# A change to a kernel

A Trainium2 kernel in Tile. Each change is traced through the code before it is run; then its result is given, and at the end why.

## The inputs

From the reference program:

~~~python
kernel_name = 'mk_adaln_ffn_d1_seqx_r4_e95f4a'
_drawn_inputs = setup_inputs
def setup_inputs(seed: int=0):
    np.random.seed(seed)
    _w = jnp.asarray
    def _rec_inputs():
        import jax
        import jax.numpy as jnp
        _rk = jax.random.key(seed)
        x = -7.109e-05 + 0.9999 * jax.random.normal(jax.random.fold_in(_rk, 1), (64, 64, 1024), jnp.float32)
        _lenS = 64 - jax.random.randint(jax.random.fold_in(_rk, 7), (64,), 0, max(1, 64 // 4) + 1, jnp.int32)
        _lenS2 = 64 - jax.random.randint(jax.random.fold_in(_rk, 8), (64,), 0, max(1, 64 // 4) + 1, jnp.int32)
        itok_B_0_15 = jax.random.randint(jax.random.fold_in(_rk, 11), (64,), 0, 16, jnp.int32)
        return (x, itok_B_0_15)
    x, itok_B_0_15 = _rec_inputs()
    def _L0_cond_setup():
        import jax, jax.numpy as jnp
        import numpy as np
        B, C, T = (64, 64, 1024)
        S, D = (16, 64)
        key = jax.random.key(seed)
        k1, k2, k3 = jax.random.split(key, 3)
        x = jax.random.normal(k1, (B, C, T), dtype=jnp.float32)
        condition = jax.random.randint(k2, (B,), 0, S, dtype=jnp.int64)
        bound = float(np.sqrt(6.0 / C))
        weights = jax.random.uniform(k3, (S, C, D), dtype=jnp.float32, minval=-bound, maxval=bound)
        return {'x': x, 'condition': condition, 'weights': weights}
    _L0_cond_all = _L0_cond_setup()
    _L0_cond_in = {k: v for k, v in _L0_cond_all.items() if k in ('weights',)}
    del _L0_cond_all
    def _L0_ffn_setup():
        import jax, jax.numpy as jnp
        import numpy as np
        BATCH, SEQ, D = (2, 512, 1024)
        K, TOPK, RANK = (64, 16, 16)
        ALPHA = 32.0
        SCALING = ALPHA / RANK
        key = jax.random.key(seed)
        k1, k2, k3, k4 = jax.random.split(key, 4)
        x = jax.random.normal(k1, (BATCH, SEQ, D), dtype=jnp.float32)
        A = jax.random.normal(k2, (K, RANK, D), dtype=jnp.float32) * 0.02
        B = jax.random.normal(k3, (K, D, RANK), dtype=jnp.float32) * 0.02
        Wr = jax.random.normal(k4, (K, D), dtype=jnp.float32) * 0.02
        return {'x': x, 'A': A, 'B': B, 'Wr': Wr}
    _L0_ffn_all = _L0_ffn_setup()
    _L0_ffn_in = {k: v for k, v in _L0_ffn_all.items() if k in ('A', 'B', 'Wr')}
    del _L0_ffn_all
    return {'x': x, 'itok_B_0_15': itok_B_0_15, 'L0_cond_weights': _L0_cond_in['weights'], 'L0_ffn_A': _L0_ffn_in['A'], 'L0_ffn_B': _L0_ffn_in['B'], 'L0_ffn_Wr': _L0_ffn_in['Wr']}
def setup_inputs(seed=0):
    import zlib
    import numpy as np
    out = dict(_drawn_inputs(seed))
    spreads = {}
    factors = {}
    for name, (base, spread) in spreads.items():
        noise = np.random.default_rng([zlib.crc32(name.encode()), seed]).standard_normal(out[name].shape)
        drawn = base * np.exp(spread * noise) if base else spread * noise
        out[name] = jnp.asarray(drawn.astype(out[name].dtype))
    for name, factor in factors.items():
        out[name] = (out[name] * factor).astype(out[name].dtype)
    return out
~~~

## The kernel

This version passes the check below.

~~~python
from contextlib import ExitStack
import concourse.bass as bass
import concourse.tile as tile
from concourse import mybir
from concourse.bass import ds, ts
from concourse.masks import make_identity
from concourse._compat import with_exitstack
F32 = mybir.dt.float32
I32 = mybir.dt.int32
AF = mybir.ActivationFunctionType
ALU = mybir.AluOpType
PSUM = bass.MemoryType.PSUM
P = 128
BANK = 512
TOPK = 16
SCALING = 2.0
TAKEN = -3.0e38
TPG = 4
@with_exitstack
def kernel_body(
    ctx: ExitStack,
    tc: tile.TileContext,
    x: bass.AP,
    cond: bass.AP,
    cw: bass.AP,
    a_t: bass.AP,
    b_t: bass.AP,
    wr_t: bass.AP,
    out: bass.AP,
):
    nc = tc.nc
    N, T = x.shape
    B = cond.shape[1]
    C, D = N // B, cw.shape[1]
    KR = a_t.shape[1]
    K = wr_t.shape[1]
    NT = N // P
    NG = NT // TPG
    HT = T // 2
    CH = HT // P
    HN = TPG * P // 2
    assert 2 * C == P and C == D and KR == T and HT == BANK and TOPK == 16
    assert 2 * K == P and NT % TPG == 0
    const = ctx.enter_context(tc.tile_pool(name="const", bufs=1))
    blocks = ctx.enter_context(tc.tile_pool(name="blocks", bufs=1))
    extra = ctx.enter_context(tc.tile_pool(name="extra", bufs=3))
    xp = ctx.enter_context(tc.tile_pool(name="xp", bufs=4))
    op = ctx.enter_context(tc.tile_pool(name="op", bufs=5))
    tmp = ctx.enter_context(tc.tile_pool(name="tmp", bufs=1))
    small = ctx.enter_context(tc.tile_pool(name="small", bufs=2))
    acc = ctx.enter_context(tc.tile_pool(name="acc", bufs=7, space=PSUM))
    ps_s = ctx.enter_context(tc.tile_pool(name="ps_s", bufs=1, space=PSUM))
    ctx.enter_context(tc.manual_schedule())
    def add(o, a, b):
        nc.vector.tensor_tensor(o, a, b, ALU.add)
    def sub(o, a, b):
        nc.vector.tensor_tensor(o, a, b, ALU.subtract)
    cond_b = const.tile([P, B], I32)
    nc.sync.dma_start(cond_b, cond.to_broadcast([P, B]))
    xs = {}
    def load_x(i: int):
        xs[i] = xp.tile([P, T], F32, tag="x", name=f"x_{i}")
        nc.sync.dma_start(xs[i], x[ts(i, P), :])
    def load_block(name, src, r, c):
        t = const.tile([P, CH, BANK], F32, name=name)
        nc.sync.dma_start(t, src[ts(r, HT), ts(c, BANK)].rearrange("(c p) k -> p c k", p=P))
        return t
    load_x(0)
    load_x(1)
    a11 = load_block("a11", a_t, 0, 0)
    load_x(2)
    load_x(3)
    row_i = const.tile([P, 1], I32)
    nc.gpsimd.iota(row_i, [[0, 1]], base=0, channel_multiplier=1)
    row = const.tile([P, 1], F32)
    nc.vector.tensor_copy(row[:C], row_i[:C])
    nc.vector.tensor_scalar(row[C:], row_i[C:], float(C), None, ALU.subtract)
    idx = const.tile([P, NT], I32)
    for j in range(2):
        h = slice(j * C, (j + 1) * C)
        nc.vector.tensor_scalar(
            idx[h],
            cond_b[h].rearrange("p (n j) -> p n j", j=2)[:, :, j],
            float(C),
            row[h],
            ALU.mult,
            ALU.add,
        )
    ident = const.tile([P, P], F32)
    make_identity(nc, ident)
    two_i = const.tile([P, K], F32)
    nc.vector.tensor_tensor(two_i, ident[:, 0:K], ident[:, K:P], ALU.add)
    ws = {}
    def gather(g: int):
        w_st = small.tile([P, TPG, D], F32, tag="w_st", name=f"w_st_{g}")
        for i in range(TPG):
            n = g * TPG + i
            nc.gpsimd.indirect_dma_start(
                out=w_st[:, i, :],
                out_offset=None,
                in_=cw,
                in_offset=bass.IndirectOffsetOnAxis(ap=idx[:, n : n + 1], axis=0),
            )
        ws[g] = w_st
    gather(0)
    wr_sb = const.tile([P, 2 * CH, K], F32)
    nc.sync.dma_start(wr_sb, wr_t.rearrange("(c p) k -> p c k", p=P))
    behind = const.tile([1, 1], F32)
    nc.sync.dma_start(behind, ws[0][0:1, 0, 0:1])
    a21 = load_block("a21", a_t, 0, 1)
    a22 = load_block("a22", a_t, 1, 1)
    a12 = load_block("a12", a_t, 1, 0)
    b12 = load_block("b12", b_t, 0, 1)
    b22 = load_block("b22", b_t, 1, 1)
    b11 = load_block("b11", b_t, 0, 0)
    b21 = load_block("b21", b_t, 1, 0)
    y, hb, yt = {}, {}, []
    for i in range(2):
        yt.append(blocks.tile([P, 2 * CH, HN], F32, name=f"y{i}"))
        for j in range(2):
            y[j, i] = yt[i][:, ts(j, CH), :]
            hb[i, j] = blocks.tile([P, CH, HN], F32, name=f"hb{i}{j}")
    gg = blocks.tile([P, TPG * P], F32, name="gg")
    def condition(g: int, i: int):
        xt = xs.pop(g * TPG + i)
        yp = [acc.tile([P, 2 * CH, D], F32, tag="acc", name=f"yp_{g}_{i}_{j}") for j in range(2)]
        for c in range(2 * CH):
            for j in range(2):
                r = slice(j * C, (j + 1) * C)
                for e in range(2):
                    nc.tensor.matmul(
                        yp[j][e * D : (e + 1) * D, c, :],
                        lhsT=xt[r, ds(c * P + e * D, D)],
                        rhs=ws[g][r, i, :],
                        start=True,
                        stop=True,
                    )
        for j in range(2):
            nc.scalar.copy(yt[i // 2][:, :, ds(i % 2 * P + j * D, D)], yp[j])
    def scores_t(g: int):
        st = ps_s.tile([P, 2, HN], F32, tag="s", name=f"st_{g}")
        for h in range(2):
            for c in range(2 * CH):
                e = slice((c % 2) * K, (c % 2 + 1) * K)
                nc.tensor.matmul(
                    st[e, h, :],
                    lhsT=wr_sb[:, c, :],
                    rhs=y[c // CH, h][:, c % CH, :],
                    start=(h == 0 and c < 2),
                    stop=(c >= 2 * CH - 2),
                    skip_group_check=True,
                )
        st_sb = tmp.tile([P, 2 * HN], F32, tag="st_sb", name=f"st_sb_{g}")
        nc.scalar.copy(st_sb, st.rearrange("p h n -> p (h n)"))
        return st_sb
    def scores(g: int, st_sb):
        sp = ps_s.tile([P, TPG, K], F32, tag="s", name=f"sp_{g}")
        for i in range(TPG):
            nc.tensor.matmul(
                sp[:, i, :], lhsT=st_sb[:, ts(i, P)], rhs=two_i, start=True, stop=True
            )
        return sp
    def route(g: int, sp, i: int):
        sc = small.tile([P, K], F32, tag="sc", name=f"sc_{g}_{i}")
        nc.vector.tensor_copy(sc, sp[:, i, :])
        top = small.tile([P, 16], F32, tag="top", name=f"top_{g}_{i}")
        left = small.tile([P, K], F32, tag="left", name=f"left_{g}_{i}")
        left2 = small.tile([P, K], F32, tag="left2", name=f"left2_{g}_{i}")
        nc.vector.max(top[:, 0:8], sc)
        neg = small.tile([P, 1], F32, tag="neg", name=f"neg_{g}_{i}")
        nc.vector.tensor_scalar(neg, top[:, 0:1], -1.0, None, ALU.mult)
        e = small.tile([P, K], F32, tag="e", name=f"e_{g}_{i}")
        nc.scalar.activation(e, sc, AF.Exp, bias=neg, scale=1.0)
        nc.vector.match_replace(
            out=left, in_to_replace=top[:, 0:8], in_values=sc, imm_value=TAKEN
        )
        nc.vector.max(top[:, 8:16], left)
        nc.vector.match_replace(
            out=left2, in_to_replace=top[:, 8:16], in_values=left, imm_value=TAKEN
        )
        gu = small.tile([P, K], F32, tag="gu", name=f"gu_{g}_{i}")
        total = small.tile([P, 1], F32, tag="total", name=f"total_{g}_{i}")
        nc.vector.scalar_tensor_tensor(
            gu, left2, TAKEN, e, ALU.is_le, ALU.mult, accum_out=total
        )
        inv = small.tile([P, 1], F32, tag="inv", name=f"inv_{g}_{i}")
        nc.vector.reciprocal(inv, total)
        g2 = small.tile([P, 2, K], F32, tag=f"g2_{i}", name=f"g2_{g}_{i}", bufs=1)
        nc.vector.tensor_scalar(
            g2,
            gu.unsqueeze(1).to_broadcast([P, 2, K]),
            inv,
            SCALING,
            ALU.mult,
            ALU.mult,
        )
        return g2
    def gates(g: int, g2s):
        gp = ps_s.tile([P, TPG, P], F32, tag="s", name=f"gp_{g}")
        for i in range(TPG):
            nc.tensor.transpose(gp[:, i, :], g2s[i].rearrange("p a k -> p (a k)"), ident)
        nc.scalar.copy(gg.rearrange("p (i n) -> p i n", n=P), gp)
    def y_sums():
        t3 = extra.tile([P, CH, HN], F32, tag="ex", name="t3")
        t2 = extra.tile([P, CH, HN], F32, tag="ex", name="t2")
        t4 = extra.tile([P, CH, HN], F32, tag="ex", name="t4")
        sub(t3, y[1, 1], y[0, 1])
        sub(y[0, 1], y[0, 1], y[0, 0])
        def rest():
            sub(t2, y[1, 1], y[0, 1])
            sub(t4, y[1, 0], t2)
        return {
            "p1": y[0, 0],
            "p2": y[1, 0],
            "p3": y[1, 1],
            "p4": t4,
            "p5": y[0, 1],
            "p6": t2,
            "p7": t3,
        }, rest
    def h_sums():
        s1 = extra.tile([P, CH, HN], F32, tag="ex", name="s1")
        s2 = extra.tile([P, CH, HN], F32, tag="ex", name="s2")
        s4 = extra.tile([P, CH, HN], F32, tag="ex", name="s4")
        l11, l12, l21, l22 = hb[0, 0], hb[1, 0], hb[0, 1], hb[1, 1]
        lo, hi = slice(0, CH // 2), slice(CH // 2, CH)
        add(s1[:, lo, :], l21[:, lo, :], l22[:, lo, :])
        sub(s2[:, lo, :], s1[:, lo, :], l11[:, lo, :])
        add(s1[:, hi, :], l21[:, hi, :], l22[:, hi, :])
        def rest():
            sub(s2[:, hi, :], s1[:, hi, :], l11[:, hi, :])
            sub(l21, l11, l21)
            sub(s4, l12, s2)
        return {"p1": l11, "p2": l12, "p3": s4, "p4": l22, "p5": s1, "p6": s2, "p7": l21}, rest
    def seven(name, mm, c11, c12, c21, c22, hooks=None, bx=None, p2_early=False):
        def hook(p):
            if hooks and p in hooks:
                hooks[p]()
        if bx is None:
            bx = acc.tile([P, BANK], F32, tag="acc", name=f"{name}_x")
            mm(bx, "p1", True)
        hook("p1")
        r1 = tmp.tile([P, BANK], F32, tag="r1", name=f"{name}_r1")
        nc.scalar.copy(r1, bx)
        by = acc.tile([P, BANK], F32, tag="acc", name=f"{name}_y")
        mm(by, "p6", True)
        hook("p6")
        a = tmp.tile([P, BANK], F32, tag="a", name=f"{name}_a")
        add(a, by, r1)
        bz = acc.tile([P, BANK], F32, tag="acc", name=f"{name}_z")
        mm(bz, "p5", True)
        hook("p5")
        b = tmp.tile([P, BANK], F32, tag="b", name=f"{name}_b")
        add(b, bz, a)
        bw = acc.tile([P, BANK], F32, tag="acc", name=f"{name}_w")
        mm(bw, "p7", True)
        hook("p7")
        if p2_early:
            mm(bx, "p2", False)
        c22(bw, b)
        hook("c22")
        mm(bz, "p3", False)
        hook("p3")
        c12(bz, a)
        mm(bw, "p4", False)
        hook("p4")
        c21(bw, a)
        if not p2_early:
            mm(bx, "p2", False)
        hook("p2")
        c11(bx)
    def experts_in(g: int, left, right, hooks=({}, {})):
        early = {}
        for q in range(CH // 2):
            def mm(bank, p, first, q=q):
                for s in range(2):
                    for c in range(CH):
                        nc.tensor.matmul(
                            bank[:, ts(s, HN)],
                            lhsT=left[p][:, c, ts(2 * q + s, P)],
                            rhs=right[p][:, c, :],
                            start=first and s == 0 and c == 0,
                            stop=c == CH - 1,
                            skip_group_check=True,
                        )
            def next_p1(mm=mm):
                early[1] = acc.tile([P, BANK], F32, tag="acc", name=f"h_{g}_1_x")
                mm(early[1], "p1", True, q=1)
            if "next" in hooks[q]:
                hooks[q]["next"].append(next_p1)
            def to(i, j):
                return hb[i, j][:, 2 * q : 2 * q + 2, :]
            def two(t):
                return t.rearrange("p (s n) -> p s n", s=2)
            def gate(o, v, j):
                nc.vector.tensor_tensor(
                    o, v, gg[:, ts(j, HN)].unsqueeze(1).to_broadcast([P, 2, HN]), ALU.mult
                )
            def part(i, j):
                def f(bank, t):
                    add(to(i, j), two(bank), two(t))
                    gate(to(i, j), to(i, j), j)
                return f
            seven(
                f"h_{g}_{q}",
                mm,
                lambda bank: gate(to(0, 0), two(bank), 0),
                part(0, 1),
                part(1, 0),
                part(1, 1),
                hooks[q],
                early.get(q),
                "next" in hooks[q],
            )
    def load_res(g: int, m: int):
        os = {}
        for i, j in ((1, 1), (0, 1), (1, 0), (0, 0)):
            n = g * TPG + 2 * i + m
            os[i, j] = op.tile([P, BANK], F32, tag="o", name=f"o_{g}_{m}_{i}{j}")
            nc.sync.dma_start(os[i, j], x[ts(n, P), ts(j, BANK)])
        return os
    def experts_out(g: int, m: int, left, right, os, hooks=None):
        def mm(bank, p, first):
            for c in range(CH):
                nc.tensor.matmul(
                    bank,
                    lhsT=left[p][:, c, ts(m, P)],
                    rhs=right[p][:, c, :],
                    start=first and c == 0,
                    stop=c == CH - 1,
                    skip_group_check=True,
                )
        def part(i, j):
            def f(bank, t=None):
                o = os[i, j]
                if t is not None:
                    add(o, o, t)
                add(o, bank, o)
                n = g * TPG + 2 * i + m
                nc.sync.dma_start(out[ts(n, P), ts(j, BANK)], o)
            return f
        seven(f"o_{g}_{m}", mm, part(0, 0), part(0, 1), part(1, 0), part(1, 1), hooks)
    s1 = const.tile([P, CH, BANK], F32, name="as1")
    s2 = const.tile([P, CH, BANK], F32, name="as2")
    s4 = const.tile([P, CH, BANK], F32, name="as4")
    al = {"p1": a11, "p2": a12, "p3": s4, "p4": a22, "p5": s1, "p6": s2, "p7": a21}
    t2 = const.tile([P, CH, BANK], F32, name="bt2")
    t3 = const.tile([P, CH, BANK], F32, name="bt3")
    t4 = const.tile([P, CH, BANK], F32, name="bt4")
    br = {"p1": b11, "p2": b21, "p3": b22, "p4": t4, "p5": b12, "p6": t2, "p7": t3}
    condition(0, 0)
    condition(0, 1)
    add(s1, a21, a22)
    sub(s2, s1, a11)
    right, next_p1, first_sp, g2s = {"p1": y[0, 0]}, [], [], []
    def scores_first():
        condition(0, 2)
        condition(0, 3)
        st_sb = scores_t(0)
        next_p1[0]()
        sums, rest = y_sums()
        rest()
        right.update(sums)
        first_sp.append(scores(0, st_sb))
        sub(a21, a11, a21)
        route_first()
        route_first()
    def route_first():
        g2s.append(route(0, first_sp[0], len(g2s)))
    def b_sums(*sums):
        def f():
            for o, a, b in sums:
                sub(o, a, b)
        return f
    first = (
        {
            "next": next_p1,
            "p1": scores_first,
            "p6": route_first,
            "p5": route_first,
            "p7": lambda: gates(0, g2s),
            "c22": lambda: sub(s4, a12, s2),
        },
        {
            "p6": b_sums((t3, b22, b12), (b12, b12, b11)),
            "p5": b_sums((t2, b22, b12)),
            "p7": b_sums((t4, b21, t2)),
        },
    )
    for g in range(NG):
        last = g + 1 == NG
        if not last:
            gather(g + 1)
            for i in range(TPG):
                load_x((g + 1) * TPG + i)
        os = load_res(g, 0)
        st = {}
        hooks = first if g == 0 else ({}, {})
        hooks[1]["p2"] = lambda: st.update(h=h_sums())
        experts_in(g, al, right, hooks)
        left, rest = st["h"]
        rest()
        def y_tile(i):
            return lambda: condition(g + 1, i)
        def turn():
            st["sp"] = scores(g + 1, st["st"])
            st["g2s"] = []
            routed()
        def routed():
            st["g2s"].append(route(g + 1, st["sp"], len(st["g2s"])))
        def y_first():
            gates(g + 1, st["g2s"])
            st["y"] = y_sums()
        if not last:
            condition(g + 1, 0)
            first_unit = {
                "p1": y_tile(1),
                "p6": y_tile(2),
                "p5": y_tile(3),
                "p7": lambda: st.update(st=scores_t(g + 1)),
                "p3": turn,
                "p4": routed,
            }
            second_unit = {"p1": routed, "p6": routed, "p3": y_first, "p4": lambda: st["y"][1]()}
        else:
            first_unit, second_unit = {}, {}
        experts_out(g, 0, left, br, os, first_unit)
        os = load_res(g, 1)
        experts_out(g, 1, left, br, os, second_unit)
        if not last:
            right = st["y"][0]
_OUT = (64, 64, 1024)
def kernel(x, itok_B_0_15, L0_cond_weights, L0_ffn_A, L0_ffn_B, L0_ffn_Wr):
    import numpy as np
    import concourse.bacc as bacc
    from concourse.bass_utils import run_bass_kernel_spmd
    B, C, T = x.shape
    K, R, _ = L0_ffn_A.shape
    laid = {
        "x": np.asarray(x).reshape(B * C, T),
        "cond": np.asarray(itok_B_0_15).reshape(1, B),
        "cw": np.asarray(L0_cond_weights).reshape(-1, L0_cond_weights.shape[2]),
        "a_t": np.asarray(L0_ffn_A).transpose(2, 1, 0).reshape(T, R * K),
        "b_t": np.asarray(L0_ffn_B).transpose(2, 0, 1).reshape(R * K, T),
        "wr_t": np.asarray(L0_ffn_Wr).T,
    }
    nc = bacc.Bacc("TRN2", target_bir_lowering=False, num_devices=1)
    arrays, args = {}, []
    for name, a in laid.items():
        a = np.ascontiguousarray(a)
        arrays[f"in_{name}_dram"] = a
        args.append(
            nc.dram_tensor(
                f"in_{name}_dram", a.shape, mybir.dt.from_np(a.dtype), kind="ExternalInput"
            ).ap()
        )
    out = nc.dram_tensor("out_dram", (B * C, T), F32, kind="ExternalOutput").ap()
    with tile.TileContext(nc) as tc:
        kernel_body(tc, *args, out)
    r = run_bass_kernel_spmd(nc, [arrays], core_ids=[0])
    return r.results[0]["out_dram"].reshape(_OUT)
~~~

## The check

Each version is built for the chip and then run in the instruction-level simulator with its race detector on. The run must end, and the outputs must be finite and agree with the reference within bounds. A version can fail by a data race, a semaphore race, a deadlock, NaN or inf, wrong values, a read of memory that it has not written, or a refusal by the build. The simulator fills memory that was never written with NaN and refuses most reads of bytes that still belong to an earlier tile. Tile gives a tile its slot at its first write; tiles of one tag take their slots in the order in which the code first writes them, while other ready work may be reordered; a deadlock over slots is found when the kernel is built.

## Change 1, to the kernel above

~~~diff
--- before.py
+++ after.py
@@ -45,12 +45,15 @@
     blocks = ctx.enter_context(tc.tile_pool(name="blocks", bufs=1))
     extra = ctx.enter_context(tc.tile_pool(name="extra", bufs=3))
     xp = ctx.enter_context(tc.tile_pool(name="xp", bufs=4))
-    op = ctx.enter_context(tc.tile_pool(name="op", bufs=5))
     tmp = ctx.enter_context(tc.tile_pool(name="tmp", bufs=1))
     small = ctx.enter_context(tc.tile_pool(name="small", bufs=2))
     acc = ctx.enter_context(tc.tile_pool(name="acc", bufs=7, space=PSUM))
     ps_s = ctx.enter_context(tc.tile_pool(name="ps_s", bufs=1, space=PSUM))
     ctx.enter_context(tc.manual_schedule())
+    first_group = ctx.enter_context(ExitStack())
+    bpool = first_group.enter_context(tc.tile_pool(name="bpool", bufs=1))
+    op = first_group.enter_context(tc.tile_pool(name="op", bufs=5))
+    bsum = first_group.enter_context(tc.tile_pool(name="bsum", bufs=3))
     def add(o, a, b):
         nc.vector.tensor_tensor(o, a, b, ALU.add)
     def sub(o, a, b):
@@ -61,8 +64,8 @@
     def load_x(i: int):
         xs[i] = xp.tile([P, T], F32, tag="x", name=f"x_{i}")
         nc.sync.dma_start(xs[i], x[ts(i, P), :])
-    def load_block(name, src, r, c):
-        t = const.tile([P, CH, BANK], F32, name=name)
+    def load_block(name, src, r, c, pool=const):
+        t = pool.tile([P, CH, BANK], F32, name=name)
         nc.sync.dma_start(t, src[ts(r, HT), ts(c, BANK)].rearrange("(c p) k -> p c k", p=P))
         return t
     load_x(0)
@@ -110,10 +113,10 @@
     a21 = load_block("a21", a_t, 0, 1)
     a22 = load_block("a22", a_t, 1, 1)
     a12 = load_block("a12", a_t, 1, 0)
-    b12 = load_block("b12", b_t, 0, 1)
-    b22 = load_block("b22", b_t, 1, 1)
-    b11 = load_block("b11", b_t, 0, 0)
-    b21 = load_block("b21", b_t, 1, 0)
+    b12 = load_block("b12", b_t, 0, 1, bpool)
+    b22 = load_block("b22", b_t, 1, 1, bpool)
+    b11 = load_block("b11", b_t, 0, 0, bpool)
+    b21 = load_block("b21", b_t, 1, 0, bpool)
     y, hb, yt = {}, {}, []
     for i in range(2):
         yt.append(blocks.tile([P, 2 * CH, HN], F32, name=f"y{i}"))
@@ -164,8 +167,8 @@
         sc = small.tile([P, K], F32, tag="sc", name=f"sc_{g}_{i}")
         nc.vector.tensor_copy(sc, sp[:, i, :])
         top = small.tile([P, 16], F32, tag="top", name=f"top_{g}_{i}")
-        left = small.tile([P, K], F32, tag="left", name=f"left_{g}_{i}")
-        left2 = small.tile([P, K], F32, tag="left2", name=f"left2_{g}_{i}")
+        left = small.tile([P, K], F32, tag="left", name=f"left_{g}_{i}", bufs=1)
+        left2 = small.tile([P, K], F32, tag="left2", name=f"left2_{g}_{i}", bufs=1)
         nc.vector.max(top[:, 0:8], sc)
         neg = small.tile([P, 1], F32, tag="neg", name=f"neg_{g}_{i}")
         nc.vector.tensor_scalar(neg, top[:, 0:1], -1.0, None, ALU.mult)
@@ -178,7 +181,7 @@
         nc.vector.match_replace(
             out=left2, in_to_replace=top[:, 8:16], in_values=left, imm_value=TAKEN
         )
-        gu = small.tile([P, K], F32, tag="gu", name=f"gu_{g}_{i}")
+        gu = small.tile([P, K], F32, tag="gu", name=f"gu_{g}_{i}", bufs=1)
         total = small.tile([P, 1], F32, tag="total", name=f"total_{g}_{i}")
         nc.vector.scalar_tensor_tensor(
             gu, left2, TAKEN, e, ALU.is_le, ALU.mult, accum_out=total
@@ -340,13 +343,175 @@
                 nc.sync.dma_start(out[ts(n, P), ts(j, BANK)], o)
             return f
         seven(f"o_{g}_{m}", mm, part(0, 0), part(0, 1), part(1, 0), part(1, 1), hooks)
+    HALF = BANK // 2
+    ORDER = ("p4", "p1", "p6", "p5", "p7", "p3", "p2")
+    LEAVES = ("p1", "p2", "p3", "p6", "p4", "p7", "p5")
+    leaf_b = {
+        (j, p): tc.dram_tile([P, 2, HALF], F32, name=f"b_{j}_{p}") for j in ORDER for p in LEAVES
+    }
+    def quads(t, w):
+        return [[t[:, 2 * i : 2 * i + 2, ts(j, w)] for j in range(2)] for i in range(2)]
+    def b_leaves(j, block):
+        (r11, r12), (r21, r22) = quads(block, HALF)
+        made = {}
+        def raw():
+            for p, t in (("p1", r11), ("p2", r21), ("p3", r22)):
+                nc.sync.dma_start(leaf_b[j, p], t)
+        def step(p, a, b):
+            def f():
+                made[p] = bsum.tile([P, 2, HALF], F32, tag="bs", name=f"bs_{j}_{p}")
+                sub(made[p], a() if callable(a) else a, b() if callable(b) else b)
+                nc.sync.dma_start(leaf_b[j, p], made[p])
+            return f
+        return [
+            raw,
+            step("p5", r12, r11),
+            step("p6", r22, lambda: made["p5"]),
+            step("p4", r21, lambda: made["p6"]),
+            step("p7", r22, r12),
+        ]
+    def leaf_sums(j, left):
+        l11, l21 = quads(left, P)[0]
+        l12, l22 = quads(left, P)[1]
+        s1 = lp.tile([P, 2, P], F32, tag="l1", name="ls1")
+        s2 = lp.tile([P, 2, P], F32, tag="l2", name="ls2")
+        s4 = lp.tile([P, 2, P], F32, tag="l4", name="ls4")
+        leaf = {"p1": l11, "p2": l12, "p3": s4, "p4": l22, "p5": s1, "p6": s2, "p7": l21}
+        def first():
+            add(s1, l21, l22)
+            sub(s2, s1, l11)
+        def second():
+            sub(l21, l11, l21)
+            sub(s4, l12, s2)
+        return leaf, first, second
+    stream = []
+    def order_of_use():
+        seq = []
+        for n in range(len(ORDER) + 1):
+            for p in LEAVES:
+                m = n - 1 if p in ("p3", "p4") else n
+                if 0 <= m < len(ORDER):
+                    seq.append((ORDER[m], p))
+        return seq
+    def fetch():
+        if to_fetch:
+            j, p = to_fetch.pop(0)
+            t = bp.tile([P, 2, HALF], F32, tag="b", name=f"bl_{j}_{p}")
+            nc.sync.dma_start(t, leaf_b[j, p])
+            stream.append(((j, p), t))
+    def load_res2(g: int):
+        os = {}
+        for i, j in ((1, 0), (0, 0), (1, 1), (0, 1)):
+            os[i, j] = rp.tile([P, 2, BANK], F32, tag="o", name=f"o_{g}_{i}{j}")
+            nc.sync.dma_start(
+                os[i, j],
+                x[ds((g * TPG + 2 * i) * P, 2 * P), ts(j, BANK)].rearrange("(s p) t -> p s t", p=P),
+            )
+        return os
+    def experts_out2(g: int, left, rest, os, sums4, hooks):
+        ms, banks, vals, leaf = {}, {}, {}, {}
+        leaf["p4"], _, second = sums4
+        held = {}
+        def store(i, j):
+            nc.sync.dma_start(
+                out[ds((g * TPG + 2 * i) * P, 2 * P), ts(j, BANK)].rearrange(
+                    "(s p) t -> p s t", p=P
+                ),
+                os[i, j],
+            )
+        def into(i, j, t):
+            add(os[i, j], os[i, j], t)
+        def gathered(j):
+            m = ms.pop(j)
+            if j == "p4":
+                into(1, 0, m)
+            elif j == "p1":
+                into(0, 0, m)
+                held["a"] = m
+            elif j == "p6":
+                add(held["a"], held["a"], m)
+            elif j == "p5":
+                add(m, m, held["a"])
+                held["u4"] = m
+                into(1, 1, m)
+            elif j == "p7":
+                into(1, 1, m)
+                store(1, 1)
+                add(held["a"], held["a"], m)
+                into(1, 0, held.pop("a"))
+                store(1, 0)
+            elif j == "p3":
+                into(0, 1, held.pop("u4"))
+                into(0, 1, m)
+                store(0, 1)
+            else:
+                into(0, 0, m)
+                store(0, 0)
+        def mm(bank, j, p, first):
+            key, t = stream.pop(0)
+            assert key == (j, p)
+            for c in range(2):
+                nc.tensor.matmul(
+                    bank,
+                    lhsT=leaf[j][p][:, c, :],
+                    rhs=t[:, c, :],
+                    start=first and c == 0,
+                    stop=c == 1,
+                    skip_group_check=True,
+                )
+            fetch()
+        def bank(j, n):
+            banks[j, n] = acc.tile([P, HALF], F32, tag="acc", name=f"l_{g}_{j}_{n}")
+            return banks[j, n]
+        def copied(j, n):
+            vals[j, n] = lt.tile([P, HALF], F32, tag=n, name=f"l_{n}")
+            nc.scalar.copy(vals[j, n], banks[j, "x"])
+        def third(j):
+            mm(banks[j, "x"], j, "p3", False)
+            nc.scalar.copy(ms[j][:, 0, HALF:], banks[j, "x"])
+        def fourth(j):
+            mm(banks[j, "w"], j, "p4", False)
+            add(ms[j][:, 1, :HALF], banks[j, "w"], vals[j, "a"])
+        for n, j in enumerate(ORDER):
+            before = ORDER[n - 1] if n else None
+            after = ORDER[n + 1] if n + 1 < len(ORDER) else None
+            ms[j] = mp.tile([P, 2, BANK], F32, tag="m", name=f"m_{g}_{j}")
+            mm(bank(j, "x"), j, "p1", True)
+            copied(j, "r1")
+            mm(bank(j, "y"), j, "p2", True)
+            add(ms[j][:, 0, :HALF], banks[j, "y"], vals[j, "r1"])
+            if before:
+                third(before)
+            mm(banks[j, "x"], j, "p6", False)
+            copied(j, "a")
+            if before:
+                fourth(before)
+            if n == 0:
+                rest()
+            if after:
+                leaf[after], f, second = leaf_sums(after, left[after])
+                f()
+                second()
+            mm(bank(j, "w"), j, "p7", True)
+            mm(banks[j, "x"], j, "p5", False)
+            copied(j, "b")
+            add(ms[j][:, 1, HALF:], banks[j, "w"], vals[j, "b"])
+            if before:
+                gathered(before)
+            if n in hooks:
+                hooks[n]()
+        def tail():
+            third(j)
+            fourth(j)
+            gathered(j)
+        return tail
     s1 = const.tile([P, CH, BANK], F32, name="as1")
     s2 = const.tile([P, CH, BANK], F32, name="as2")
     s4 = const.tile([P, CH, BANK], F32, name="as4")
     al = {"p1": a11, "p2": a12, "p3": s4, "p4": a22, "p5": s1, "p6": s2, "p7": a21}
-    t2 = const.tile([P, CH, BANK], F32, name="bt2")
-    t3 = const.tile([P, CH, BANK], F32, name="bt3")
-    t4 = const.tile([P, CH, BANK], F32, name="bt4")
+    t2 = bpool.tile([P, CH, BANK], F32, name="bt2")
+    t3 = bpool.tile([P, CH, BANK], F32, name="bt3")
+    t4 = bpool.tile([P, CH, BANK], F32, name="bt4")
     br = {"p1": b11, "p2": b21, "p3": b22, "p4": t4, "p5": b12, "p6": t2, "p7": t3}
     condition(0, 0)
     condition(0, 1)
@@ -387,48 +552,117 @@
             "p7": b_sums((t4, b21, t2)),
         },
     )
+    leaf_steps = [f for j in ORDER for f in b_leaves(j, br[j])]
+    def b_step(k, then=None):
+        def f():
+            for _ in range(k):
+                if leaf_steps:
+                    leaf_steps.pop(0)()
+            if then:
+                then()
+        return f
+    tail, st = None, {}
     for g in range(NG):
         last = g + 1 == NG
+        nxt = {}
         if not last:
             gather(g + 1)
             for i in range(TPG):
                 load_x((g + 1) * TPG + i)
-        os = load_res(g, 0)
-        st = {}
-        hooks = first if g == 0 else ({}, {})
-        hooks[1]["p2"] = lambda: st.update(h=h_sums())
+        if g == 0:
+            os = load_res(g, 0)
+            hooks = first
+        else:
+            if g == 1:
+                first_group.close()
+                later = ctx.enter_context(ExitStack())
+                bp = later.enter_context(tc.tile_pool(name="bp", bufs=14, reuse_waits="tile"))
+                mp = later.enter_context(tc.tile_pool(name="mp", bufs=4, reuse_waits="tile"))
+                rp = later.enter_context(tc.tile_pool(name="rp", bufs=4, reuse_waits="tile"))
+                lp = later.enter_context(tc.tile_pool(name="lp", bufs=2, reuse_waits="tile"))
+                lt = later.enter_context(tc.tile_pool(name="lt", bufs=2, reuse_waits="tile"))
+            os = load_res2(g)
+            to_fetch = order_of_use()
+            for _ in range(14):
+                fetch()
+            def p1(tail=tail, st=st):
+                if tail:
+                    tail()
+                routed(st)
+            hooks = (
+                {
+                    "p1": p1,
+                    "p6": lambda st=st: routed(st),
+                    "p5": lambda st=st: routed(st),
+                    "p7": lambda g=g, st=st: gates(g, st["g2s"]),
+                },
+                {},
+            )
+        def h_first(g=g, nxt=nxt):
+            nxt["h"] = h_sums()
+            if g:
+                nxt["l4"] = leaf_sums("p4", hb[1, 1])
+                nxt["l4"][1]()
+                nxt["l4"][2]()
+        hooks[1]["p2"] = h_first
         experts_in(g, al, right, hooks)
-        left, rest = st["h"]
-        rest()
-        def y_tile(i):
+        left, rest = nxt["h"]
+        def y_tile(i, g=g):
             return lambda: condition(g + 1, i)
-        def turn():
-            st["sp"] = scores(g + 1, st["st"])
-            st["g2s"] = []
-            routed()
-        def routed():
-            st["g2s"].append(route(g + 1, st["sp"], len(st["g2s"])))
-        def y_first():
-            gates(g + 1, st["g2s"])
-            st["y"] = y_sums()
-        if not last:
+        def turn(g=g, nxt=nxt):
+            nxt["sp"] = scores(g + 1, nxt["st"])
+            nxt["g2s"] = []
+            nxt["g"] = g + 1
+        def routed(st):
+            st["g2s"].append(route(st["g"], st["sp"], len(st["g2s"])))
+        def scored(g=g, nxt=nxt):
+            nxt["st"] = scores_t(g + 1)
+        def y_first(nxt=nxt):
+            nxt["y"] = y_sums()
+        def y_then(nxt=nxt):
+            nxt["y"][1]()
+        if g == 0:
+            rest()
             condition(g + 1, 0)
             first_unit = {
-                "p1": y_tile(1),
-                "p6": y_tile(2),
-                "p5": y_tile(3),
-                "p7": lambda: st.update(st=scores_t(g + 1)),
-                "p3": turn,
-                "p4": routed,
+                "p1": b_step(2, y_tile(1)),
+                "p6": b_step(2, y_tile(2)),
+                "p5": b_step(3, y_tile(3)),
+                "p7": b_step(3, scored),
+                "p3": b_step(2, turn),
+                "p4": b_step(2),
+                "p2": b_step(2),
             }
-            second_unit = {"p1": routed, "p6": routed, "p3": y_first, "p4": lambda: st["y"][1]()}
+            second_unit = {
+                "p1": b_step(3),
+                "p6": b_step(3),
+                "p5": b_step(3),
+                "p7": b_step(3),
+                "p3": b_step(3, y_first),
+                "p4": b_step(3, y_then),
+                "p2": b_step(35, lambda nxt=nxt: routed(nxt)),
+            }
+            experts_out(g, 0, left, br, os, first_unit)
+            os = load_res(g, 1)
+            experts_out(g, 1, left, br, os, second_unit)
         else:
-            first_unit, second_unit = {}, {}
-        experts_out(g, 0, left, br, os, first_unit)
-        os = load_res(g, 1)
-        experts_out(g, 1, left, br, os, second_unit)
+            if last:
+                hooks = {}
+            else:
+                hooks = {
+                    0: y_tile(0),
+                    1: y_tile(1),
+                    2: y_tile(2),
+                    3: y_tile(3),
+                    4: scored,
+                    5: lambda turn=turn, y_first=y_first: (turn(), y_first()),
+                    6: lambda y_then=y_then, nxt=nxt: (y_then(), routed(nxt)),
+                }
+            tail = experts_out2(g, left, rest, os, nxt["l4"], hooks)
         if not last:
-            right = st["y"][0]
+            right = nxt["y"][0]
+        st = nxt
+    tail()
 _OUT = (64, 64, 1024)
 def kernel(x, itok_B_0_15, L0_cond_weights, L0_ffn_A, L0_ffn_B, L0_ffn_Wr):
     import numpy as np
~~~

### Trace

1. The diff in order.
- Pools: `op` moves into an inner stack `first_group`, beside `bpool` (1 buffer) and `bsum` (3).
- `load_block` takes a pool. The four b blocks and bt2, bt3, bt4 go to `bpool`.
- `left`, `left2` and `gu` drop to one buffer.
- New code: DRAM tiles `leaf_b`, and the functions `b_leaves`, `leaf_sums`, `order_of_use`, `fetch`, `load_res2` and `experts_out2`.
- Main loop: group 0 keeps the old output path and writes 49 leaves to DRAM. Groups 1 to 7 use pools bp 14, mp 4, rp 4, lp 2 and lt 2, and each group's `tail` is deferred into the next `experts_in`, the last group's to after the loop.

2. Space, in bytes per partition, with NT=32, CH=4, HN=256.
- const: 256+32+32+128+512+256+2048+32 = 3296, plus seven blocks of 8192, gives 60640.
- blocks 34816, extra 12288, xp 16384, tmp 8192.
- small: 2048+512+128+256+256+64+512+256+64+64+2048 = 6208.
- These make 138528. The first group adds 57344+10240+6144 = 73728, for 212256.
- The later pools are 28672+16384+16384+6144+6144 = 73728, the same total.
- The Trainium skill's SBUF page gives 224 − 16, about 208 KiB usable, or about 212,800 bytes. Both phases fit, with about 550 bytes to spare.
- PSUM stays at 7+1 banks.

3. Are all leaves written before use? There are 7×5 = 35 steps. The first unit runs 2+2+3+3+2+2+2 = 16, the second 18 before its last hook, and `b_step(35, ...)` takes the one left. The in-place b sums ran in `experts_in(0)`, so every `br[j]` is final. `bsum` has a slot each for p5, p6 and p4, then p7 takes p5's slot after its readers. This closes.

4. Does the stream order match? `order_of_use` gives, per n, p1, p2, previous p3, p6, previous p4, p7, p5. The loop issues exactly those, and n=7 yields only (p2,p3) and (p2,p4), which are the tail's. The assertion holds. After 47 products two tiles remain in `stream`, and the next group's fourteen fetches bring the count to 16 on 14 slots.

5. Leaf arithmetic.
- Bank x holds p1, then p1+p6, then +p5, then +p3. Bank y holds p2. Bank w holds p7, then p7+p4.
- Outputs: c11 = y+r1, c22 = w+b, c12 = x after p3, c21 = w+a. These equal the combinations in `seven`.
- `gathered` forms outer c21 = p4+(p1+p6+p7), c22 = p1+p6+p5+p7, c12 = u4+p3, c11 = p1+p2. All are right.
- Only the first product in each bank has start set on c==0, so no accumulation loses its bits. Each vector add has at most one PSUM input.

6. Can in-place left sums destroy operands?
- `leaf_sums("p4", hb[1,1])` follows both halves of `s1`, the only later need of hb[1,1].
- `rest()` runs at n=0 before `leaf_sums("p1")` alters hb[0,0].
- The tail reads a quadrant of hb[1,0], and `experts_in` writes hb only from `c22` on, after the p1 hook.
- `y_sums` at n=5 first writes t3, while the old s1 slot is free. t2 and t4 are written at n=6, after `fourth("p3")` read the old s4.
- This closes.

7. Slots of mp: at n=5 the live tiles are p1 (`a`), p5 (`u4`), p7 and p3, four in four slots. The p6 tile was released at n=3. lp holds at most two per tag, and so does lt. Free-pool allocation suffices.

8. Routing: one route at the end of the group, then hooks p1, p6 and p5, make four before `gates` at p7. The score bank is reused only after the fourth route. gg is written before the first gate in `c22`.

9. Does the tail cross another queue? The last two fetches of group 2 wait on slots read by the tail's matmuls. Those matmuls sit on TensorE behind `p1` of `experts_in(2)` and need no later fetch, so that wait alone ends. The base has the same shape: `load_x(6)` waits for `condition(0, 2)`, written later but on TensorE.

10. The residual pool rp has four slots.
- Group 1 fills them with (1,0), (0,0), (1,1), (0,1).
- Stores (1,1) and (1,0) are issued at n=5 and (0,1) at n=6. `store(0, 0)` is in `gathered("p2")`, which is inside `tail`.
- At g=2, `load_res2(2)` runs before `experts_in(2, ...)`, whose p1 hook calls group 1's tail.
- Three loads find slots. The fourth, `nc.sync.dma_start(os[i, j], ...)` for (0,1), needs the slot of group 1's (0,0).
- That slot's last readers and writers are `into(0, 0, m)` and the store, and the store is also `nc.sync.dma_start`, later in code.

11. Can the store pass the load? The kernel enters `tc.manual_schedule()`, and its `behind` DMA has a purpose only if the sync queue keeps code order. The Trainium skill's DMA page says that a DMA's semaphore wait happens on the issuing sequencer before dispatch. With code order kept, SP stands at the fourth load and never issues the store that frees its slot. The cycle is load, slot, store, same queue. It appears first at g=2 and would repeat to g=7. If the builder instead lets the store overtake a slot-blocked load, the cycle vanishes. The printed lines do not define `manual_schedule` further.

12. Weighing: space, stream order, arithmetic and in-place sums all close. The one open fault is the residual slot held across the deferred tail. It hits on every run if queue order is code order, and would be found at build as a slot deadlock. A deadlock is forecast, with real doubt about how far the builder may reorder.

Verdict before the run: it deadlocks (chance of passing: 44 in 100).

### Result

The version deadlocked.

~~~text
DeadlockException: Deadlock detected!
Tile w_st_5_3490 (needed by I-3493, InstDMACopy from kernel.py::101) is waiting for a slot of tag 'w_st' of pool 'small' (bufs=2); all of that tag's slots are held by w_st_3_1884, w_st_4_2687.
Tile o_2_01_1911 (needed by I-1912, InstDMACopy from kernel.py::406) is waiting for a slot of tag 'o' of pool 'rp' (bufs=4); all of that tag's slots are held by o_1_00_1112, o_2_00_1907, o_2_10_1905, o_2_11_1909.
If the tiles on a line above must be live at the same time, raise bufs= for their tag or give some of them another tag.
  line 692, in kernel: with tile.TileContext(nc) as tc:
~~~

## Trying a fix

Steps 10 to 12 found it: `o_2_01_1911` is the fourth load, and `o_1_00_1112` holds the slot whose store lies in `tail`. The `w_st_5_3490` line follows from the stall. Moving that load after `tail()` is one cure; a fifth 4096-byte slot alone exceeds the spare of about 550 bytes.

~~~diff
--- before.py
+++ after.py
@@ -400,7 +400,6 @@
             nc.sync.dma_start(t, leaf_b[j, p])
             stream.append(((j, p), t))
-    def load_res2(g: int):
-        os = {}
-        for i, j in ((1, 0), (0, 0), (1, 1), (0, 1)):
+    def load_res2(g: int, os, parts):
+        for i, j in parts:
             os[i, j] = rp.tile([P, 2, BANK], F32, tag="o", name=f"o_{g}_{i}{j}")
             nc.sync.dma_start(
@@ -582,11 +581,12 @@
                 lp = later.enter_context(tc.tile_pool(name="lp", bufs=2, reuse_waits="tile"))
                 lt = later.enter_context(tc.tile_pool(name="lt", bufs=2, reuse_waits="tile"))
-            os = load_res2(g)
+            os = load_res2(g, {}, ((1, 0), (0, 0), (1, 1)))
             to_fetch = order_of_use()
             for _ in range(14):
                 fetch()
-            def p1(tail=tail, st=st):
+            def p1(tail=tail, st=st, g=g, os=os):
                 if tail:
                     tail()
+                load_res2(g, os, ((0, 1),))
                 routed(st)
             hooks = (
~~~

The store of (0,0) now precedes the load of (0,1), first read in `gathered("p3")` at n=6. Space is unchanged. Two fetches called in the tail precede that store and wait for the group's first two leaf products, which need neither the store nor the load, so no cycle returns. A fault in the leaf path that the deadlock hid remains the main risk, but the recount favours a pass. Chance of passing: 80 in 100.

The patched version passed the check.

The run confirms the moved load under the build and in the simulator, not on a chip. The patch cures the fault: `store(0, 0)` now precedes the load of (0,1). It gives up that load's early issue; it now also stands behind the tail's two fetches, with its first read at n=6. A fifth `rp` slot, paid for by two of the fourteen `bp` tiles, is another place to mend, untested. No part of change 1 is lost.

## Why change 1 failed

The rule is this: with the sync queue kept in code order, a load may not wait for a slot whose release is written later on that queue. The message supports it; `manual_schedule` itself is not defined in the print. In the original kernel every `part` stored its residual tile before the next `load_res`, so no tile was held across a deferred tail.

On a chip. The build stops while the instructions are being ordered, so no program exists and nothing reaches a chip.

The trace in hindsight. The forecast was right, and steps 10 and 11 decided it; both hold. Step 11 rested partly on a guess about `manual_schedule`; the result bears out that the store does not overtake the blocked load. Step 9 leaves out that each tail product also calls `fetch()`: with fourteen group-2 tiles ahead, those two fetches wait for the first two leaf products of group 2. The patched version keeps those waits, and they resolve because the products need no residual tile. The trace did not foresee the `w_st` line, a likely consequence. The space totals recount to 212256 bytes in both phases.

To carry over. When a change defers the last store of a group into a later call, check that no load on the same DMA queue, written before that call, needs the slot that the deferred store releases.
